# A change to a kernel

A Trainium2 kernel in raw Bass. Each change is traced through the code before it is run; then its result is given, and at the end why.

## The inputs

From the reference program:

~~~python
kernel_name = 'mk_adaln_ffn_d2_seqx_r4_2b4a86'
~~~

The reference program's inputs, by name, type and shape:

~~~text
x: float32 [2, 1024, 256]
fside_16xSxS_0: float32 [16, 1024, 1024]
cond_64: float32 [2, 64]
mask_BxS_bk0: bool [2, 1024]
L0_cond_g_in: float32 [256]
L0_cond_null_attn_bias: float32 [16]
L0_cond_Wq: float32 [256, 1024]
L0_cond_Wkv: float32 [256, 128]
L0_cond_Wo: float32 [1024, 256]
L0_cond_g_out: float32 [256]
L0_ffn_norm_weight: float32 [256]
L0_ffn_router_weight: float32 [16, 256]
L0_ffn_router_bias: float32 [16]
L0_ffn_fc1_weight: float32 [16, 1024, 256]
L0_ffn_fc1_bias: float32 [16, 1024]
L0_ffn_fc2_weight: float32 [16, 256, 1024]
L0_ffn_fc2_bias: float32 [16, 256]
L1_cond_wt: float32 [8, 256]
L1_cond_wg: float32 [8, 64]
L1_cond_w_gate: float32 [8, 256, 128]
L1_cond_w_up: float32 [8, 256, 128]
L1_cond_w_down: float32 [8, 128, 256]
L1_cond_sw_gate: float32 [256, 256]
L1_cond_sw_up: float32 [256, 256]
L1_cond_sw_down: float32 [256, 256]
L1_ffn_w_router: float32 [256, 8]
L1_ffn_w1: float32 [8, 256, 1024]
L1_ffn_b1: float32 [8, 1024]
L1_ffn_w2: float32 [8, 1024, 256]
L1_ffn_b2: float32 [8, 256]
~~~

## The kernel

This version passes the check below. Parts that the changes do not touch are left out, as marked.

~~~python
from contextlib import ExitStack
import concourse.bass as bass
from concourse import mybir
P = 128
F32 = mybir.dt.float32
I32 = mybir.dt.int32
U32 = mybir.dt.uint32
U8 = mybir.dt.uint8
F32R = mybir.dt.float32r
HIGH = -4096
ALU = mybir.AluOpType
ACT = mybir.ActivationFunctionType
AX = mybir.AxisListType.X
ds = bass.ds
B, N, D = 2, 1024, 256
KD = D // P
T = B * N // P
QT = N // P
H, DH = 16, 64
E0, F0 = 16, 1024
FC = F0 // P
CAP = B * N // E0
E1, M1 = 8, 128
EG = E1 + 2
# ... lines 25 to 30 stand in the diff
CW = B * N // CPE
assert CAP == P and F0 == 1024
def bcast(ap, n):
    return ap.unsqueeze(2).to_broadcast([ap.shape[0], ap.shape[1], n])
def repeat(ap, n):
    return ap.unsqueeze(1).to_broadcast([ap.shape[0], n, ap.shape[1]])
def done(n):
    return n + 1
def moe_kernel(nc, x, bias, cond, condT, mask, g_in, null_bias, wq, wkv, wo, g_out, norm_w, rw, rb,
               w1, b1, w2, b2, wt, wg, wgate, wup, wdown, wr, v1, c1, v2, c2, out, upto="end"):
    with ExitStack() as ctx:
        def sem(name):
            return ctx.enter_context(nc.semaphore(name))
        def sb(name, shape, dt=F32, into=ctx):
            return into.enter_context(nc.sbuf_tensor(name, shape, dt))
        def ps(name, shape, into):
            return into.enter_context(nc.psum_tensor(name, shape, F32))
        def dram(name, shape):
            return nc.dram_tensor(name, shape, F32, kind="Internal").ap()
# ... lines 50 to 56 stand in the diff
        w1_sb = sb("w1_sb", [P, RING, KD, F0])
        w2_sb = sb("w2_sb", [P, RING, FC, D])
        stats = sb("stats", [P, T, 6])
        mom = sb("mom", [P, 5, T])
        MEAN, VAR, RSTD, TMP, TMQ = range(5)
        gi = sb("gi", [P, 1], U32)
        si = sb("si", [P, 1], U32)
        held = sb("held", [P, 4])
        w_in = [sem(f"w_in{u}") for u in range(RING)]
        consts_done = sem("consts_done")
        x_in = sem("x_in")
        def load_expert(eng, w1t, w2t, e, u):
            eng.dma_start(w1_sb[:, u], w1t[e].rearrange("(k p) f -> p k f", p=P)).then_inc(w_in[u], 16)
            eng.dma_start(w2_sb[:, u], w2t[e].rearrange("(c p) d -> p c d", p=P)).then_inc(w_in[u], 16)
        def load_expert_at(eng, w1t, w2t, e, u):
            eng.dma_start(w1_sb[:, u], w1t[ds(e, 1)].rearrange("a (k p) f -> p (a k) f", p=P)).then_inc(w_in[u], 16)
            eng.dma_start(w2_sb[:, u], w2t[ds(e, 1)].rearrange("a (c p) d -> p (a c) d", p=P)).then_inc(w_in[u], 16)
        def held_here(pool, n):
            pool.tensor_tensor(held[:, n:n + 1], ones[:, 0:1], ones[:, 0:1], ALU.mult)
# ... lines 76 to 86 left out
        gtab = sb("gtab", [P, E0 + 1], into=mid)
# ... lines 88 to 90 left out
        wq_in, wo_in = sem("wq_in"), sem("wo_in")
# ... lines 92 to 120 left out
        with nc.Block() as block:
            @block.sync
            def _(sp):
# ... lines 124 to 141 left out
            def _(pool):
# ... lines 143 to 149 left out
                pool.affine_select(out=ident[:], in_=ident[:], compare_op=ALU.not_equal, fill=1.0, base=0,
                                   pattern=[[-1, P]], channel_multiplier=1).then_inc(consts_done, 1)
# ... lines 152 to 154 left out
                pool.affine_select(out=window[:], in_=window[:], compare_op=ALU.is_ge, fill=HIDE, base=N - P,
                                   pattern=[[-1, 2 * N - P]], channel_multiplier=1).then_inc(pool_step, 1)
            @block.vector
            def _(dve):
# ... lines 159 to 170 left out
        def live_tiles(eng, name, on_tile, on_keys=None, after=None):
# ... lines 172 to 202 left out
                def _(sp):
                    for s in (stats_done, xn_t, xn_kept, kv_kept):
                        sp.sem_inc(s, 1)
                    sp.wait_ge(acc0_zero, 16)
                @block.gpsimd
                def _(pool):
                    def tile(b, qt, n):
                        pool.wait_ge(xn_col, 2 * n + 2)
                        pool.tensor_tensor(held[:, 0:1], ones[:, 0:1], ones[:, 0:1], ALU.mult)
                        pool.tensor_copy(xnT[:, :, ds(b * N + qt * P, P)], xcol[:]).then_inc(xn_kept, 1)
                    live_tiles(pool, "pool_kv", tile)
# ... lines 214 to 216 left out
                    def link(ins):
                        steps[0] += 1
                        ins.then_inc(moments, 1)
                        dve.wait_ge(moments, steps[0])
# ... lines 221 to 286 left out
        with ExitStack() as ph:
# ... lines 288 to 315 left out
            KSTEP = 20
            NEGATED = (5, 9, 13, 16)
            FSTEP = 24
# ... lines 319 to 404 left out
                        def turn(g):
                            pe.wait_ge(p_ready, nk * 16 + 4 * g + 4)
                            if g == 0:
                                pe.wait_ge(q_done, nq + 2)
                            if g >= 2:
                                pe.wait_ge(pt_ready, nk * 4 + g - 1)
                            for i, h in enumerate(heads(g)):
                                ins = pe.transpose(pT[:, g % 2, i * P:(i + 1) * P], sc[:, h], ident[:])
                            ins.then_inc(t_done, 1)
# ... lines 414 to 434 left out
                    def columns(n):
                        act.wait_ge(row_turned, n + 1)
                        act.activation(col[:].rearrange("p k t -> p (k t)"), pT[:, 0, 0:D], ACT.Copy).then_inc(col_ready, 1)
# ... lines 438 to 608 left out
        with ExitStack() as picked:
# ... lines 610 to 629 left out
                earlier = sb("earlier", [P, P], into=ph)
# ... lines 631 to 689 left out
                        def link(ins):
                            put(ins)
                            dve.wait_ge(step, steps[0])
# ... lines 693 to 754 left out
                    def _(act):
                        act.wait_ge(soft, 2)
                        act.activation(lg[:], lg[:], ACT.Exp).then_inc(soft_exp, 1)
# ... lines 758 to 785 left out
            def expert_phase(tag, src, width, dst, out_width, gidx, sidx, gates, from_row, b1t, b2t, w1t, w2t,
                             experts, act_fn, counts):
                with ExitStack() as ph:
                    G = sb(tag + "G", [P, width + 1], into=ph)
# ... lines 790 to 792 left out
                    yg = sb(tag + "yg", [P, out_width], into=ph)
                    pX = ps(tag + "pX", [P, 512], ph)
                    pH = ps(tag + "pH", [P, 2, 512], ph)
                    pY = ps(tag + "pY", [P, 512], ph)
# ... lines 797 to 800 left out
                    def per_block(eng, name, body, begin=None):
# ... lines 802 to 808 left out
                        nblk, _ = counts
                        reg = eng.alloc_register(f"{tag}_{name}")
# ... lines 811 to 821 left out
                    with nc.Block() as block:
                        @block.sync
                        def _(sp):
# ... lines 825 to 835 left out
                        def _(pool):
                            def gather(j, n):
                                pool.tensor_copy(gi[:], gidx[:, ds(j, 1)] if not isinstance(j, int) else gidx[:, j:j + 1]).then_inc(gi_set, 1)
                                pool.wait_ge(gi_set, j + 1)
                                held_here(pool, 0)
                                pool.indirect_dma_start(G[:, 0:width], None, src, bass.IndirectOffsetOnAxis(ap=gi[:], axis=0)).then_inc(gathered, 16)
# ... lines 842 to 848 left out
                            def body(j, e, u):
# ... lines 850 to 860 left out
                                pool.indirect_dma_start(dst, bass.IndirectOffsetOnAxis(ap=si[:], axis=0), yg[:], None,
                                                        compute_op=ALU.add).then_inc(scattered, 16)
                            per_block(pool, "pool", body)
                        @block.tensor
                        def _(pe):
                            def turn(j):
                                pe.wait_ge(gathered, j * 16 + 16)
                                for k in range(KD):
                                    ins = pe.transpose(pX[:, k * P:(k + 1) * P], G[:, k * P:(k + 1) * P], ident[:])
                                ins.then_inc(turned, 1)
                            turn(0)
                            def begin(r, e, u):
                                pe.wait_ge(w_in[u], r * 32 + (w_round[0] + 1) * 32)
                            def body(j, e, u):
# ... lines 875 to 883 left out
                                for c in range(FC):
                                    pe.wait_ge(gelu_done, j * FC + c + 1)
                                    ins = pe.matmul(pY[:, 0:D], hT[:, c], w2_sb[:, u, c], start=(c == 0), stop=(c == FC - 1))
                                ins.then_inc(fc2_done, 1)
                            per_block(pe, "pe", body, begin)
                        @block.scalar
                        def _(act):
                            def body(j, e, u):
                                act.wait_ge(fc2_done, done(j))
                                for c in range(FC):
                                    if c % 4 == 0:
                                        act.wait_ge(fc1_done, j * 2 + c // 4 + 1)
                                    act.activation(hT[:, c], pH[:, c // 4, (c % 4) * P:(c % 4 + 1) * P], act_fn,
                                                   bias=b1t[:, ds(e, 1), c]).then_inc(gelu_done, 1)
                            per_block(act, "act", body)
                        @block.vector
                        def _(dve):
                            def column(j):
                                dve.wait_ge(turned, j + 1)
# ... lines 903 to 906 left out
                                dve.tensor_copy(XT[:].rearrange("p k t -> p (k t)"), pX[:, 0:D]).then_inc(xt_ready, 1)
                            dve.memset(G[:, width:width + 1], 0.0).then_inc(spare_set, 1)
                            dve.wait_ge(spare_set, 1)
                            column(0)
                            def body(j, e, u):
                                dve.wait_ge(fc1_done, j * 2 + 2)
                                column(j + 1)
                                dve.wait_ge(fc2_done, done(j + 1))
                                dve.wait_ge(yg_ready, done(j))
                                dve.tensor_tensor(yt[:], pY[:, 0:D], b2t[:, ds(e, 1)].rearrange("p a d -> p (a d)"), ALU.add).then_inc(y_read, 1)
                                dve.wait_ge(y_read, done(j + 1))
                                dve.wait_ge(scattered, j * 16 + 16)
                                gate = gates[:, ds(j, 1)]
                                if out_width > D:
                                    dve.tensor_scalar(yg[:, D:D + 1], gate, 1.0, None, ALU.mult)
                                dve.tensor_scalar(yg[:, 0:D], yt[:], gate, None, ALU.mult).then_inc(yg_ready, 1)
                            per_block(dve, "dve", body)
                    return gathered, scattered
            w_round = [0]
            expert_phase("m", table[0:B * N, :], ROW, acc0, D + 1, idx, idx, gtab, True, b1_sb, b2_sb, w1, w2,
                         E0, ACT.Gelu, None)
        if upto == "moe0":
# ... lines 929 to 935 stand in the diff
        best2 = sb("best2", [P, 2, T], into=late)
        red = sb("red", [P, 2, T], into=late)
# ... lines 938 to 945 stand in the diff
        x_high, x_split, x_kept = sem("x_high"), sem("x_split"), sem("x_kept")
        def softmax(dve, link, link_exp):
            link(dve.tensor_reduce(red[:, 0], lg[:], AX, ALU.max))
            link(dve.tensor_tensor(lg[:], lg[:], bcast(red[:, 0], E1), ALU.subtract))
# ... lines 950 to 952 left out
            link(dve.tensor_tensor(lg[:], lg[:], bcast(red[:, 1], E1), ALU.mult))
        def top_two(dve, link):
            for n in range(2):
                link(dve.tensor_reduce(best2[:, n], lg[:], AX, ALU.max))
                link(dve.tensor_tensor(scr[:], lg[:], bcast(best2[:, n], E1), ALU.is_equal))
                link(dve.tensor_tensor(scr[:], scr[:], repeat(rev[:], T), ALU.mult))
                link(dve.tensor_reduce(red[:, 0], scr[:], AX, ALU.max))
# ... lines 960 to 975 stand in the diff
            eng.dma_start(gw[:, u], wgate[one].rearrange("a (k p) m -> p (a k) m", p=P)).then_inc(cw_in[u], 16)
            eng.dma_start(uw[:, u], wup[one].rearrange("a (k p) m -> p (a k) m", p=P)).then_inc(cw_in[u], 16)
            eng.dma_start(dw[:, u], wdown[one].rearrange("a p d -> p (a d)")).then_inc(cw_in[u], 16)
        class Logits:
            def __init__(self, tag, ph, rows, router, banks, cond_bias=None, shared=None):
                self.rows, self.router, self.cond_bias = rows, router, cond_bias
                self.lT = shared.lT if shared else sb(tag + "lT", [E1, 2, CH], into=ph)
                self.pt = shared.pt if shared else ps(tag + "pt", [P, 2, KD, 512], ph)
                self.pl, self.pb = banks[:, 0:2], banks[:, 2]
                self.row_ready, self.turned, self.low_ready, self.high_ready, self.lg_done, self.lt_ready, self.back = [
                    sem(tag + n) for n in ("row_ready", "turned", "low_ready", "high_ready", "lg_done", "lt_ready", "back")]
# ... lines 987 to 1000 left out
            def tensor(self, pe, rows_are, logits_may, back_may):
                for c in range(NCH):
# ... lines 1003 to 1006 left out
                    for k in range(KD):
# ... lines 1008 to 1010 left out
                        ins.then_inc(self.turned, 1)
# ... lines 1012 to 1022 left out
            def scalar(self, act, between=None):
                def keep(c):
# ... lines 1025 to 1027 left out
                    bias = 0.0 if self.cond_bias is None else self.cond_bias[:, c * CH // N:c * CH // N + 1]
# ... lines 1029 to 1040 left out
        with ExitStack() as ph:
# ... lines 1042 to 1064 left out
            pY = low_banks[:].rearrange("p (a b) n -> p a b n", a=2)
# ... lines 1066 to 1090 left out
            def gated_tensor(pe):
# ... lines 1092 to 1105 left out
                def body(e, s, u, c, last):
# ... lines 1107 to 1127 left out
            def gated_scalar(act):
                def body(e, s, u, c, last):
                    if c == 2 and not (isinstance(e, int) and e == EG - 1):
                        act.wait_ge(w_high, 2 * e + 4)
                        gated_keep(act, 1 - u)
                    act.wait_ge(up_done, s + 1)
                    act.wait_ge(hid_ready, done(s))
                    act.activation(ga[:], pG[:, c % 2], ACT.Copy).then_inc(ga_ready, 1)
# ... lines 1136 to 1139 left out
            def gated_vector(dve):
                dve.wait_ge(x_kept, NCH)
                dve.wait_ge(x_split, NCH)
                dve.memset(xc[:], 0.0).then_inc(acc_done, 1)
                def hidden(s, at):
# ... lines 1145 to 1147 left out
                    dve.tensor_tensor(hid[:, at], lk[:], pU[:, at], ALU.mult).then_inc(hid_ready, 1)
                hidden(0, 0)
                def body(e, s, u, c, last):
                    if c == 1 and not (isinstance(e, int) and e == EG - 1):
                        dve.wait_ge(cw_in[1 - u], (s - (u * NCH + c)) * 6 + (48 if u == 0 else 96))
# ... lines 1153 to 1158 left out
                    for j in range(4):
                        t = 4 * c + j
                        ins = dve.scalar_tensor_tensor(xc[:, t], pY[:, c % 2, j // 2, (j % 2) * D:(j % 2 + 1) * D],
                                                       W[:, t, ds(e, 1)], xc[:, t], ALU.mult, ALU.add)
                    ins.then_inc(acc_done, 1)
                all_steps(dve, body)
            with nc.Block() as block:
                @block.sync
                def _(sp):
                    for s in (hid_ready, acc_done):
                        sp.sem_inc(s, 1)
                    sp.dma_start(wt_sb[:], wt).then_inc(f_in, 16)
                    sp.dma_start(wg_sb[:], wg).then_inc(f_in, 16)
                    sp.dma_start(cT[:], condT).then_inc(f_in, 16)
                    sp.dma_start(wr_sb[:], wr).then_inc(f_in, 16)
                    for c in range(NCH):
# ... lines 1175 to 1187 stand in the diff
                    sp.wait_ge(acc_done, done(STEPS + 1))
                    sp.dma_start(ytab.rearrange("(t p) d -> p t d", p=P), xc[:]).then_inc(y_out, 16)
                    sp.wait_ge(y_out, 16)
                @block.gpsimd
                def _(pool):
                    pool.iota(rev[:], pattern=[[-1, E1]], base=E1, channel_multiplier=0,
                              allow_small_or_imprecise_dtypes=True).then_inc(late_const, 1)
                    pool.memset(zpad[:], 0.0).then_inc(late_const, 1)
                    pool.memset(W[:, :, E1:EG], 1.0).then_inc(late_const, 1)
                    for c in range(NCH):
                        at = slice(CH * c, CH * c + CH)
                        pool.wait_ge(x_high, c + 1)
                        pool.tensor_tensor(xparts[:, 1, :, at], x1T[:, :, at], xhigh[:, :, at], ALU.subtract).then_inc(x_split, 1)
                    gated_pool(pool)
                @block.vector
                def _(dve):
                    steps = [0]
                    def link(ins):
                        steps[0] += 1
                        ins.then_inc(f_step, 1)
                        dve.wait_ge(f_step, steps[0])
                    def columns(c):
                        route.vector_half(dve, c)
                        dve.wait_ge(route.low_ready, c + 1)
                        dve.wait_ge(route.high_ready, c + 1)
                        at = slice(CH * c, CH * c + CH)
                        upper_bits(dve, xhigh[:, :, at], x1T[:, :, at]).then_inc(x_high, 1)
                    for c in range(NCH):
                        ts = slice(TC * c, TC * c + TC)
# ... lines 1217 to 1228 left out
                    dve.wait_ge(route.back, NCH)
# ... lines 1230 to 1244 left out
                    dve.wait_ge(second.back, NCH)
                    link(dve.tensor_copy(lg[:].rearrange("p t e -> p (t e)"), second.pb[:, 0:T * E1]))
                @block.scalar
                def _(act):
                    act.wait_ge(cond_done, 1)
                    act.activation(cond_bias[:], pc[0:E1, 0:B], ACT.Copy).then_inc(cond_kept, 1)
                    act.wait_ge(cond_kept, 1)
                    def keep_high(c):
                        at = slice(CH * c, CH * c + CH)
                        act.wait_ge(x_high, c + 1)
                        act.activation(xparts[:, 0, :, at], xhigh[:, :, at], ACT.Copy).then_inc(x_kept, 1)
                    route.scalar(act, lambda c: keep_high(c - 2) if c >= 2 else None)
                    act.wait_ge(f_step, 3 * NCH + 3)
                    act.activation(lg[:], lg[:], ACT.Exp, scale=0.5).then_inc(f_exp, 1)
# ... lines 1259 to 1261 left out
                    keep_high(3)
# ... lines 1263 to 1265 left out
                def _(pe):
                    pe.wait_ge(f_in, 64)
                    pe.matmul(pc[0:E1, 0:B], wg_sb[:], cT[:], start=True, stop=True).then_inc(cond_done, 1)
                    route.tensor(pe, lambda c: pe.wait_ge(route.row_ready, TC * c + TC), lambda: None, lambda: None)
                    gated_tensor(pe)
                    def sums_are(s):
                        pe.wait_ge(acc_done, done(s + 2))
                    second.tensor(pe, lambda c: sums_are(STEPS - NCH + c), lambda: sums_are(STEPS - 2),
# ... lines 1274 to 1303 stand in the diff
            (h_const, h_step, h_exp, counted, a_ready, a_used) = [sem(f"h_{n}") for n in (
# ... lines 1305 to 1329 stand in the diff
                    steps = [0]
                    def link(ins):
                        steps[0] += 1
                        ins.then_inc(h_step, 1)
# ... lines 1334 to 1340 stand in the diff
                    for n in range(4):
# ... lines 1342 to 1359 stand in the diff
                                           pP[:, 0:T * E1], ALU.add))
                    for n in range(2):
# ... lines 1362 to 1408 stand in the diff
            @block.sync
            def _(sp):
                sp.dma_start(out.rearrange("b n d -> (b n) d"), acc1[0:B * N, :]).then_inc(result_out, 16)
                sp.wait_ge(result_out, 16)
_OUTS = [((B, N, D), "float32")]
def kernel(**i):
# ... lines 1415 to 1417 left out
    halves = lambda w: w.reshape(D, 2, M1).transpose(1, 0, 2)
    cols = lambda w: w.reshape(KD, P, -1).transpose(1, 0, 2)
    laid = {
        "x": i["x"], "bias": i["fside_16xSxS_0"], "cond": i["cond_64"], "condT": i["cond_64"].T,
        "mask": i["mask_BxS_bk0"].reshape(1, B * N),
        "g_in": i["L0_cond_g_in"].reshape(KD, P).T, "null_bias": i["L0_cond_null_attn_bias"].reshape(1, H),
        "wq": i["L0_cond_Wq"], "wkv": i["L0_cond_Wkv"], "wo": i["L0_cond_Wo"],
        "g_out": i["L0_cond_g_out"].reshape(1, D), "norm_w": i["L0_ffn_norm_weight"].reshape(1, D),
        "rw": cols(np.asarray(i["L0_ffn_router_weight"]).T), "rb": i["L0_ffn_router_bias"].reshape(1, E0),
        "w1": i["L0_ffn_fc1_weight"].transpose(0, 2, 1), "b1": i["L0_ffn_fc1_bias"].reshape(E0, FC, P).transpose(2, 0, 1),
        "w2": i["L0_ffn_fc2_weight"].transpose(0, 2, 1), "b2": i["L0_ffn_fc2_bias"].reshape(1, E0 * D),
        "wt": cols(np.asarray(i["L1_cond_wt"]).T), "wg": i["L1_cond_wg"].T,
        "wgate": np.concatenate([i["L1_cond_w_gate"], halves(i["L1_cond_sw_gate"])]),
        "wup": np.concatenate([i["L1_cond_w_up"], halves(i["L1_cond_sw_up"])]),
# ... lines 1432 to 1438 stand in the diff
    for name, a in laid.items():
        a = np.ascontiguousarray(a)
        arrays[f"in_{name}"] = a
# ... lines 1442 to 1447 left out
~~~

## The check

Each version is built for the chip and then run in the instruction-level simulator with its race detector on. The run must end, and the outputs must be finite and agree with the reference within bounds. A version can fail by a data race, a semaphore race, a deadlock, NaN or inf, wrong values, a read of memory that it has not written, or a refusal by the build. The simulator fills memory that was never written with NaN and refuses most reads of bytes that still belong to an earlier tile.

## Change 1, to the kernel above

~~~diff
--- before.py
+++ after.py
@@ -25,6 +25,12 @@
 BLK = 2 * B * N // P + E1
 ROW = D + E0
 RING = 4
+SUB = 96
+NSUB = 3
+WIDE = SUB * NSUB
+WBLK = 2 * B * N // WIDE + E1
+WCOLS = NSUB * (WBLK + 3)
+ROUND = 12582912.0
 EPS = 1e-5
 HIDE = -1e38
 CPE = P // E0
@@ -50,7 +56,7 @@
         table = dram("table", (B * N + P, ROW))
         acc0 = dram("acc0", (B * N, D + 1))
         ytab = dram("ytab", (B * N, D))
-        acc1 = dram("acc1", (B * N + P, D))
+        acc1 = dram("acc1", (B * N + WIDE, D))
         x_sb = sb("x_sb", [P, T, D])
         ident = sb("ident", [P, P])
         ones = sb("ones", [P, P])
@@ -929,7 +935,6 @@
             return
         mid.close()
         late = ctx.enter_context(ExitStack())
-        xc = sb("xc", [P, T, D], into=late)
         W = sb("W", [P, T, EG], into=late)
         lg = sb("lg2", [P, T, E1], into=late)
         oh = sb("oh", [P, 2, T, E1], into=late)
@@ -938,8 +943,10 @@
         scr = sb("scr", [P, T, E1], into=late)
         rev = sb("rev", [P, E1], into=late)
         c1_sb = sb("c1_sb", [P, E1, FC], into=late)
-        c2_sb = sb("c2_sb", [P, E1, D], into=late)
+        c2_sb = sb("c2_sb", [P, E1, KD], into=late)
         zpad = sb("zpad", [P, D], into=late)
+        dense = ctx.enter_context(ExitStack())
+        xc = sb("xc", [P, T, D], into=dense)
         late_const = sem("late_const")
         c_late = sem("c_late")
         acc1_set = sem("acc1_set")
@@ -960,16 +967,16 @@
                 link(dve.tensor_tensor(oh[:, n], scr[:], bcast(red[:, 0], E1), ALU.is_equal))
                 if n == 0:
                     link(dve.scalar_tensor_tensor(lg[:], oh[:, 0], -4.0, lg[:], ALU.mult, ALU.add))
-        x1T = sb("x1T", [P, KD, B * N], into=late)
-        xparts = sb("xparts", [P, 2, KD, B * N], F32R, into=late)
+        x1T = sb("x1T", [P, KD, B * N], into=dense)
+        xparts = sb("xparts", [P, 2, KD, B * N], F32R, into=dense)
         NCH, CH = 4, 512
         STEPS = EG * NCH
         TC = CH // P
         def upper_bits(eng, part, whole):
             return eng.tensor_scalar(part.bitcast(I32), whole.bitcast(I32), HIGH, None, ALU.bitwise_and)
-        gw = sb("gw", [P, 2, KD, M1], into=late)
-        uw = sb("uw", [P, 2, KD, M1], into=late)
-        dw = sb("dw", [P, 2, D], into=late)
+        gw = sb("gw", [P, 2, KD, M1], into=dense)
+        uw = sb("uw", [P, 2, KD, M1], into=dense)
+        dw = sb("dw", [P, 2, D], into=dense)
         cw_in = [sem(f"cw_in{u}") for u in range(2)]
         def load_gated(eng, e, u):
             one = ds(e, 1)
@@ -1175,13 +1182,14 @@
                         sp.dma_start(sums[:, TC * c:TC * c + TC],
                                      acc0[CH * c:CH * (c + 1), :].rearrange("(t p) d -> p t d", p=P)).then_inc(sums_in[c], 16)
                     sp.dma_start(c1_sb[:], c1).then_inc(c_late, 16)
-                    sp.dma_start(c2_sb[:].rearrange("p e d -> p (e d)"), c2.partition_broadcast(P)).then_inc(c_late, 16)
+                    sp.dma_start(c2_sb[:], c2).then_inc(c_late, 16)
                     for u in range(2):
                         load_gated(sp, u, u)
                     sp.wait_ge(route.row_ready, T)
                     sp.dma_start(acc1[0:B * N, :].rearrange("(t p) d -> p t d", p=P), x_sb[:]).then_inc(acc1_set, 16)
                     sp.wait_ge(late_const, 2)
-                    sp.dma_start(acc1[B * N:B * N + P, :], zpad[:]).then_inc(acc1_set, 16)
+                    sp.dma_start(acc1[B * N:B * N + WIDE, :].rearrange("(s p) d -> p s d", p=SUB),
+                                 repeat(zpad[0:SUB], NSUB)).then_inc(acc1_set, 16)
                     sp.wait_ge(f_in, 64)
                     sp.wait_ge(c_late, 32)
                     gated_sync(sp)
@@ -1274,30 +1282,48 @@
                                   lambda: sums_are(STEPS - 1))
         if upto == "y":
             return
-        COLS = BLK + 2
-        gtab = sb("gates2", [P, COLS], into=late)
-        gidx = sb("gidx", [P, COLS], U32, into=late)
-        sidx = sb("sidx", [P, COLS], U32, into=late)
+        dense.close()
+        w1h = sb("w1h", [P, 2, KD, F0], F32R, into=late)
+        w1l = sb("w1l", [P, 2, KD, F0], F32R, into=late)
+        w2h = sb("w2h", [P, 2, FC, D], F32R, into=late)
+        w2l = sb("w2l", [P, 2, FC, D], F32R, into=late)
+        w_hi, w_lo = sem("w_hi"), sem("w_lo")
+        W_ROUND = E0 // RING
+        def keep_high(act, e):
+            act.wait_ge(w_in[e % RING], 32 * (W_ROUND + 1 + e // RING))
+            act.activation(w1h[:, e % 2].rearrange("p k f -> p (k f)"),
+                           w1_sb[:, e % RING].rearrange("p k f -> p (k f)"), ACT.Copy).then_inc(w_hi, 1)
+            act.activation(w2h[:, e % 2].rearrange("p c d -> p (c d)"),
+                           w2_sb[:, e % RING].rearrange("p c d -> p (c d)"), ACT.Copy).then_inc(w_hi, 1)
+        def low_first(dve, e):
+            dve.wait_ge(w_hi, 2 * e + 1)
+            dve.tensor_tensor(w1l[:, e % 2].rearrange("p k f -> p (k f)"), w1_sb[:, e % RING].rearrange("p k f -> p (k f)"),
+                              w1h[:, e % 2].rearrange("p k f -> p (k f)"), ALU.subtract).then_inc(w_lo, 1)
+        def low_second(dve, e):
+            dve.wait_ge(w_hi, 2 * e + 2)
+            dve.tensor_tensor(w2l[:, e % 2].rearrange("p c d -> p (c d)"), w2_sb[:, e % RING].rearrange("p c d -> p (c d)"),
+                              w2h[:, e % 2].rearrange("p c d -> p (c d)"), ALU.subtract).then_inc(w_lo, 1)
+        COLS = WCOLS
+        gtab = sb("gates2", [SUB, COLS], into=late)
+        gidx = sb("gidx", [SUB, COLS], U32, into=late)
+        sidx = sb("sidx", [SUB, COLS], U32, into=late)
         nblk = sb("nblk", [1, E1], I32, into=late)
-        ends = sb("ends", [1, E1], I32, into=late)
         with ExitStack() as ph:
             before = sb("before", [P, P], into=ph)
-            zeros = sb("zeros", [P, P], into=ph)
             lane = sb("lane", [P, P], into=ph)
             token = sb("token", [P, T], into=ph)
-            spare = sb("spare", [P, 1], into=ph)
+            spare = sb("spare", [SUB, COLS], into=ph)
             M = sb("M", [P, T, E1], into=ph)
             tot = sb("tot", [P, 2, T, E1], into=ph)
             slot = sb("slot", [P, T, E1], into=ph)
             blocks = sb("blocks", [P, 4, E1], into=ph)
-            blocksi = sb("blocksi", [P, 2, E1], I32, into=ph)
             at = sb("at", [P, 2, T], into=ph)
-            ati = sb("ati", [P, 2, 2, T], I32, into=ph)
             lanes = sb("lanes", [P, 2, T], into=ph)
             block_of = sb("block_of", [P, 2, T], into=ph)
-            A = sb("A", [P, T, 2, P], into=ph)
+            A = sb("A", [P, T, 2, SUB], into=ph)
             Bv = sb("Bv", [P, T, 2, 3, COLS], into=ph)
-            empty = sb("empty", [P, COLS], into=ph)
+            empty = sb("empty", [SUB, COLS], into=ph)
+            tok1 = sb("tok1", [SUB, COLS], into=ph)
             pP = ps("h_pP", [P, 512], ph)
             pQ = ps("h_pQ", [P, 512], ph)
             pM = ps("h_pM", [P, 512], ph)
@@ -1305,25 +1331,24 @@
                 "const", "step", "exp", "counted", "a_ready", "a_used")]
             m_ready = sem("h_m_ready")
             b_ready = sem("h_b_ready")
+            g_ready = sem("h_g_ready")
             with nc.Block() as block:
                 @block.gpsimd
                 def _(pool):
                     pool.iota(lane[:], pattern=[[1, P]], base=0, channel_multiplier=0,
                               allow_small_or_imprecise_dtypes=True).then_inc(h_const, 1)
-                    pool.iota(token[:], pattern=[[P, T]], base=0, channel_multiplier=1,
+                    pool.iota(token[:], pattern=[[P, T]], base=1, channel_multiplier=1,
                               allow_small_or_imprecise_dtypes=True).then_inc(h_const, 1)
-                    pool.iota(spare[:], pattern=[[0, 1]], base=B * N, channel_multiplier=1,
+                    pool.iota(spare[:], pattern=[[0, COLS // NSUB], [SUB, NSUB]], base=B * N, channel_multiplier=1,
                               allow_small_or_imprecise_dtypes=True).then_inc(h_const, 1)
-                    pool.memset(zeros[:], 0.0).then_inc(h_const, 1)
                     pool.affine_select(out=before[:], in_=ones[:], compare_op=ALU.is_ge, fill=0.0, base=-1,
                                        pattern=[[1, P]], channel_multiplier=-1).then_inc(h_const, 1)
-                    pool.wait_ge(h_const, 5)
+                    pool.wait_ge(h_const, 4)
                     for c in range(NCH):
                         ts = slice(TC * c, TC * c + TC)
                         for n in range(2):
                             pool.wait_ge(b_ready, 2 * c + n + 1)
-                            pool.tensor_tensor(Bv[:, ts, n, 0], Bv[:, ts, n, 2], bcast(token[:, ts], COLS), ALU.mult)
-                            pool.tensor_tensor(Bv[:, ts, n, 1], Bv[:, ts, n, 2], bcast(best2[:, n, ts], COLS),
+                            pool.tensor_tensor(Bv[:, ts, n, 0], Bv[:, ts, n, 2], bcast(token[:, ts], COLS),
                                                ALU.mult).then_inc(a_ready, 1)
                 @block.vector
                 def _(dve):
@@ -1334,7 +1359,7 @@
                         dve.wait_ge(h_step, steps[0])
                     softmax(dve, link, lambda: dve.wait_ge(h_exp, 1))
                     top_two(dve, link)
-                    dve.wait_ge(h_const, 5)
+                    dve.wait_ge(h_const, 4)
                     dve.tensor_tensor(M[:], oh[:, 0], oh[:, 1], ALU.add).then_inc(m_ready, 1)
                     dve.wait_ge(counted, 1)
                     link(dve.tensor_copy(tot[:, 0].rearrange("p t e -> p (t e)"), pQ[:, 0:T * E1]))
@@ -1342,18 +1367,16 @@
                         a, b, w = n % 2, (n + 1) % 2, 1 << n
                         link(dve.tensor_copy(tot[:, b, 0:w], tot[:, a, 0:w]))
                         link(dve.tensor_tensor(tot[:, b, w:T], tot[:, a, w:T], tot[:, a, 0:T - w], ALU.add))
-                    link(dve.tensor_scalar(blocksi[:, 0], tot[:, 0, T - 1], float(P - 1), None, ALU.add))
-                    link(dve.tensor_scalar(blocksi[:, 1], blocksi[:, 0], 7, None, ALU.arith_shift_right))
-                    link(dve.tensor_copy(blocks[:, 0], blocksi[:, 1]))
+                    link(dve.tensor_scalar(blocks[:, 0], tot[:, 0, T - 1], 1.0 / WIDE, 0.5 - 0.5 / WIDE, ALU.mult, ALU.add))
+                    link(dve.tensor_scalar(blocks[:, 0], blocks[:, 0], ROUND, ROUND, ALU.add, ALU.subtract))
                     link(dve.tensor_copy(blocks[:, 3], blocks[:, 0]))
                     for n in range(3):
                         a, b, w = (0, 1, 2)[n], (1, 2, 0)[n], 1 << n
                         link(dve.tensor_copy(blocks[:, b, 0:w], blocks[:, a, 0:w]))
                         link(dve.tensor_tensor(blocks[:, b, w:E1], blocks[:, a, w:E1], blocks[:, a, 0:E1 - w], ALU.add))
                     link(dve.tensor_copy(nblk[:], blocks[0:1, 3]))
-                    link(dve.tensor_copy(ends[:], blocks[0:1, 0]))
                     link(dve.tensor_tensor(blocks[:, 3], blocks[:, 0], blocks[:, 3], ALU.subtract))
-                    link(dve.tensor_scalar(blocks[:, 3], blocks[:, 3], float(P), None, ALU.mult))
+                    link(dve.tensor_scalar(blocks[:, 3], blocks[:, 3], float(WIDE), float(WIDE), ALU.mult, ALU.add))
                     link(dve.tensor_copy(slot[:, 0], blocks[:, 3]))
                     link(dve.tensor_tensor(slot[:, 1:T], tot[:, 0, 0:T - 1], repeat(blocks[:, 3], T - 1), ALU.add))
                     link(dve.tensor_tensor(slot[:].rearrange("p t e -> p (t e)"), slot[:].rearrange("p t e -> p (t e)"),
@@ -1362,47 +1385,220 @@
                         ins = dve.tensor_tensor(oh[:, n], slot[:], oh[:, n], ALU.mult)
                     link(ins)
                     link(dve.tensor_reduce(at[:], oh[:], AX, ALU.add))
-                    link(dve.tensor_copy(ati[:, 0], at[:]))
-                    link(dve.tensor_scalar(ati[:, 1], ati[:, 0], P - 1, None, ALU.bitwise_and))
-                    link(dve.tensor_copy(lanes[:], ati[:, 1]))
-                    link(dve.tensor_scalar(ati[:, 1], ati[:, 0], 7, None, ALU.arith_shift_right))
-                    link(dve.tensor_copy(block_of[:], ati[:, 1]))
+                    link(dve.tensor_scalar(block_of[:], at[:], 1.0 / SUB, 0.5 / SUB - 0.5, ALU.mult, ALU.add))
+                    link(dve.tensor_scalar(block_of[:], block_of[:], ROUND, ROUND, ALU.add, ALU.subtract))
+                    link(dve.scalar_tensor_tensor(lanes[:], block_of[:], -float(SUB), at[:], ALU.mult, ALU.add))
                     cols = lane[:, 0:COLS]
                     for c in range(NCH):
                         ts = slice(TC * c, TC * c + TC)
                         for n in range(2):
-                            dve.tensor_tensor(A[:, ts, n], repeat(lane[:], TC), bcast(lanes[:, n, ts], P), ALU.is_equal)
+                            dve.tensor_tensor(A[:, ts, n], repeat(lane[:, 0:SUB], TC), bcast(lanes[:, n, ts], SUB), ALU.is_equal)
                             dve.tensor_tensor(Bv[:, ts, n, 2], repeat(cols, TC), bcast(block_of[:, n, ts], COLS),
                                               ALU.is_equal).then_inc(b_ready, 1)
                     dve.wait_ge(a_used, 1)
-                    link(dve.tensor_copy(gidx[:], pM[:, 0:COLS]))
-                    link(dve.tensor_copy(gtab[:], pM[:, COLS:2 * COLS]))
-                    link(dve.tensor_scalar(empty[:], pM[:, 2 * COLS:3 * COLS], -1.0, 1.0, ALU.mult, ALU.add))
-                    link(dve.tensor_scalar(empty[:], empty[:], spare[:, 0:1], None, ALU.mult))
-                    link(dve.tensor_tensor(sidx[:], empty[:], pM[:, 0:COLS], ALU.add))
+                    link(dve.tensor_scalar(tok1[:], pM[0:SUB, 0:COLS], 1.0, 0.0, ALU.subtract, ALU.max))
+                    dve.tensor_copy(gidx[:], tok1[:])
+                    link(dve.tensor_scalar(empty[:], pM[0:SUB, 0:COLS], 0.0, None, ALU.is_equal))
+                    link(dve.tensor_tensor(empty[:], empty[:], spare[:], ALU.mult))
+                    link(dve.tensor_tensor(sidx[:], empty[:], tok1[:], ALU.add))
+                    link(dve.tensor_copy(gtab[:], pM[0:SUB, COLS:2 * COLS]))
                 @block.scalar
                 def _(act):
                     act.wait_ge(h_step, 2)
                     act.activation(lg[:], lg[:], ACT.Exp).then_inc(h_exp, 1)
+                    keep_high(act, 0)
+                    for c in range(NCH):
+                        for n in range(2):
+                            act.wait_ge(b_ready, 2 * c + n + 1)
+                            for t in range(TC * c, TC * c + TC):
+                                ins = act.activation(Bv[:, t, n, 1], Bv[:, t, n, 2], ACT.Copy, scale=best2[:, n, t:t + 1])
+                            ins.then_inc(g_ready, 1)
                 @block.tensor
                 def _(pe):
-                    pe.wait_ge(h_const, 5)
+                    pe.wait_ge(h_const, 4)
                     pe.wait_ge(m_ready, 1)
                     pe.matmul(pP[:, 0:T * E1], before[:], M[:].rearrange("p t e -> p (t e)"), start=True, stop=True)
                     pe.matmul(pQ[:, 0:T * E1], ones[:], M[:].rearrange("p t e -> p (t e)"), start=True, stop=True).then_inc(counted, 1)
-                    pe.matmul(pM[:, 0:P], zeros[:], zeros[:], start=True, stop=False)
                     for t in range(T):
                         if t % TC == 0:
                             pe.wait_ge(a_ready, 2 * (t // TC) + 2)
+                            pe.wait_ge(g_ready, 2 * (t // TC) + 2)
                         for n in range(2):
-                            pe.matmul(pM[:, 0:3 * COLS], A[:, t, n], Bv[:, t, n].rearrange("p v c -> p (v c)"),
-                                      start=False, stop=False)
-                    pe.matmul(pM[:, 0:P], zeros[:], zeros[:], start=False, stop=True).then_inc(a_used, 1)
+                            ins = pe.matmul(pM[0:SUB, 0:2 * COLS], A[:, t, n], Bv[:, t, n, 0:2].rearrange("p v c -> p (v c)"),
+                                            start=(t == 0 and n == 0), stop=(t == T - 1 and n == 1))
+                    ins.then_inc(a_used, 1)
         if upto == "route1":
             return
-        w_round[0] = E0 // RING
-        expert_phase("n", ytab, D, acc1, D, gidx, sidx, gtab, False, c1_sb, c2_sb, v1, v2,
-                     E1, ACT.Gelu_apprx_tanh, (nblk, ends))
+        with ExitStack() as ph:
+            G = sb("nG", [SUB, NSUB, D], into=ph)
+            xh = sb("nxh", [P, KD, WIDE], F32R, into=ph)
+            xl = sb("nxl", [P, KD, WIDE], F32R, into=ph)
+            h = sb("nh", [P, FC, WIDE], into=ph)
+            hh = sb("nhh", [P, FC, WIDE], F32R, into=ph)
+            hl = sb("nhl", [P, FC, WIDE], F32R, into=ph)
+            yT = sb("nyT", [P, KD, WIDE], into=ph)
+            yg = sb("nyg", [SUB, NSUB, D], into=ph)
+            gi3 = sb("gi3", [SUB, NSUB], U32, into=ph)
+            si3 = sb("si3", [SUB, NSUB], U32, into=ph)
+            pX = ps("npX", [P, 2, 512], ph)
+            pH = ps("npH", [P, 4, 512], ph)
+            pY = ps("npY", [P, 2, 512], ph)
+            (gathered, turned, xh_ready, x_ready, fc1_done, gelu_done, hh_ready, h_ready, fc2_done, y_biased, y_turned,
+             yg_ready, scattered, gi_set, si_set, y_zero) = [sem(f"n_{n}") for n in (
+                 "gathered", "turned", "xh_ready", "x_ready", "fc1_done", "gelu_done", "hh_ready", "h_ready", "fc2_done",
+                 "y_biased", "y_turned", "yg_ready", "scattered", "gi_set", "si_set", "y_zero")]
+            def per_block(eng, name, body, begin=None):
+                reg = eng.alloc_register(f"n_{name}")
+                eng.reg_mov(reg, 0)
+                for e in range(E1):
+                    if begin:
+                        begin(eng.snap(reg), e)
+                    n = eng.value_load(nblk[0:1, e:e + 1], min_val=0, max_val=WBLK)
+                    with eng.If(n > 0):
+                        with eng.Fori(0, n):
+                            body(eng.snap(reg), e)
+                            eng.reg_add(reg, reg, 1)
+                return eng.snap(reg)
+            with nc.Block() as block:
+                @block.sync
+                def _(sp):
+                    sp.sem_inc(gelu_done, FC)
+                    for s in (fc2_done, y_biased):
+                        sp.sem_inc(s, 1)
+                    for e in range(E1 - RING):
+                        sp.wait_ge(w_lo, 2 * e + 2)
+                        load_expert(sp, v1, v2, e + RING, e)
+                @block.gpsimd
+                def _(pool):
+                    def gather(j):
+                        pool.tensor_copy(gi3[:], gidx[:, ds((j + 1) * NSUB, NSUB)] if not isinstance(j, int)
+                                         else gidx[:, (j + 1) * NSUB:(j + 2) * NSUB]).then_inc(gi_set, 1)
+                        pool.wait_ge(gi_set, j + 1)
+                        held_here(pool, 0)
+                        for s in range(NSUB):
+                            pool.indirect_dma_start(G[:, s], None, ytab, bass.IndirectOffsetOnAxis(ap=gi3[:, s:s + 1], axis=0)).then_inc(gathered, 16)
+                    def scatter(j):
+                        pool.wait_ge(scattered, j * (16 * NSUB) + 16)
+                        held_here(pool, 2)
+                        pool.tensor_copy(si3[:], sidx[:, ds(j * NSUB, NSUB)]).then_inc(si_set, 1)
+                        pool.wait_ge(yg_ready, j + 1)
+                        pool.wait_ge(si_set, j + 1)
+                        held_here(pool, 3)
+                        for s in range(NSUB):
+                            pool.indirect_dma_start(acc1, bass.IndirectOffsetOnAxis(ap=si3[:, s:s + 1], axis=0), yg[:, s], None,
+                                                    compute_op=ALU.add).then_inc(scattered, 16)
+                    gather(0)
+                    pool.dma_start(held[:, 1:2], ones[:, 0:1]).then_inc(scattered, 16)
+                    pool.wait_ge(scattered, 16)
+                    pool.wait_ge(turned, 1)
+                    pool.wait_ge(gathered, 16 * NSUB)
+                    gather(1)
+                    def body(j, e):
+                        scatter(j)
+                        pool.wait_ge(turned, j + 2)
+                        pool.wait_ge(gathered, j * (16 * NSUB) + 32 * NSUB)
+                        held_here(pool, 1)
+                        gather(j + 2)
+                    scatter(per_block(pool, "pool", body))
+                @block.tensor
+                def _(pe):
+                    def turn(j):
+                        pe.wait_ge(gathered, j * (16 * NSUB) + 16 * NSUB)
+                        for k in range(KD):
+                            for s in range(NSUB):
+                                ins = pe.transpose(pX[:, k, s * SUB:(s + 1) * SUB], G[:, s, k * P:(k + 1) * P],
+                                                   ident[0:SUB, 0:SUB])
+                        ins.then_inc(turned, 1)
+                    def turn_back(j):
+                        pe.wait_ge(y_biased, j + 1)
+                        for s in range(NSUB):
+                            for k in range(KD):
+                                ins = pe.transpose(pX[0:SUB, s // 2, (s % 2) * D + k * P:(s % 2) * D + (k + 1) * P],
+                                                   yT[:, k, s * SUB:(s + 1) * SUB], ident[:])
+                        ins.then_inc(y_turned, 1)
+                    pe.wait_ge(y_zero, 1)
+                    turn(0)
+                    def begin(j, e):
+                        pe.wait_ge(w_hi, 2 * e + 2)
+                        pe.wait_ge(w_lo, 2 * e + 2)
+                    def body(j, e):
+                        u = e % 2
+                        pe.wait_ge(x_ready, j + 1)
+                        for c in range(FC):
+                            if c == FC // 2:
+                                turn_back(j)
+                            pe.wait_ge(gelu_done, j * FC + c + 5)
+                            for k in range(KD):
+                                at = slice(c * P, (c + 1) * P)
+                                pe.matmul(pH[:, c % 4, 0:WIDE], w1l[:, u, k, at], xh[:, k], start=(k == 0), stop=False)
+                                pe.matmul(pH[:, c % 4, 0:WIDE], w1h[:, u, k, at], xl[:, k], start=False, stop=False)
+                                ins = pe.matmul(pH[:, c % 4, 0:WIDE], w1h[:, u, k, at], xh[:, k], start=False, stop=(k == KD - 1))
+                            ins.then_inc(fc1_done, 1)
+                        pe.wait_ge(yg_ready, j + 1)
+                        turn(j + 1)
+                        for c in range(FC):
+                            if c % 2 == 0:
+                                pe.wait_ge(h_ready, j * (FC // 2) + c // 2 + 1)
+                            for k in range(KD):
+                                at = slice(k * P, (k + 1) * P)
+                                pe.matmul(pY[:, k, 0:WIDE], w2l[:, u, c, at], hh[:, c], start=(c == 0), stop=False)
+                                pe.matmul(pY[:, k, 0:WIDE], w2h[:, u, c, at], hl[:, c], start=False, stop=False)
+                                ins = pe.matmul(pY[:, k, 0:WIDE], w2h[:, u, c, at], hh[:, c], start=False, stop=(c == FC - 1))
+                        ins.then_inc(fc2_done, 1)
+                    total = per_block(pe, "pe", body, begin)
+                    pe.wait_ge(x_ready, total + 1)
+                    turn_back(total)
+                @block.scalar
+                def _(act):
+                    def columns(j):
+                        act.wait_ge(turned, j + 1)
+                        act.activation(xh[:], pX[:, :, 0:WIDE], ACT.Copy).then_inc(xh_ready, 1)
+                    columns(0)
+                    def begin(j, e):
+                        if e + 1 < E1:
+                            act.wait_ge(fc2_done, j + 1)
+                            keep_high(act, e + 1)
+                    def body(j, e):
+                        for c in range(FC):
+                            act.wait_ge(fc1_done, j * FC + c + 1)
+                            act.activation(h[:, c], pH[:, c % 4, 0:WIDE], ACT.Gelu_apprx_tanh,
+                                           bias=c1_sb[:, e, c:c + 1]).then_inc(gelu_done, 1)
+                        columns(j + 1)
+                        act.wait_ge(fc2_done, j + 2)
+                        act.activation(yT[:, 0], pY[:, 0, 0:WIDE], ACT.Identity, bias=c2_sb[:, e, 0:1])
+                        act.activation(yT[:, 1], pY[:, 1, 0:WIDE], ACT.Identity, bias=c2_sb[:, e, 1:2]).then_inc(y_biased, 1)
+                    per_block(act, "act", body, begin)
+                @block.vector
+                def _(dve):
+                    def columns(j):
+                        dve.wait_ge(xh_ready, j + 1)
+                        dve.tensor_tensor(xl[:], pX[:, :, 0:WIDE], xh[:], ALU.subtract).then_inc(x_ready, 1)
+                    def gated(j):
+                        dve.wait_ge(y_turned, j + 1)
+                        dve.wait_ge(scattered, j * (16 * NSUB) + 16)
+                        for s in range(NSUB):
+                            ins = dve.tensor_scalar(yg[:, s], pX[0:SUB, s // 2, (s % 2) * D:(s % 2 + 1) * D],
+                                                    gtab[:, ds(j * NSUB + s, 1)], None, ALU.mult)
+                        ins.then_inc(yg_ready, 1)
+                    dve.memset(yT[:], 0.0).then_inc(y_zero, 1)
+                    low_first(dve, 0)
+                    columns(0)
+                    low_second(dve, 0)
+                    def begin(j, e):
+                        if e + 1 < E1:
+                            low_first(dve, e + 1)
+                            low_second(dve, e + 1)
+                    def body(j, e):
+                        for p in range(FC // 2):
+                            if p == FC // 4:
+                                gated(j)
+                            two = slice(2 * p, 2 * p + 2)
+                            dve.wait_ge(gelu_done, j * FC + 2 * p + 2 + FC)
+                            dve.tensor_copy(hh[:, two], h[:, two]).then_inc(hh_ready, 1)
+                            dve.wait_ge(hh_ready, j * (FC // 2) + p + 1)
+                            dve.tensor_tensor(hl[:, two], h[:, two], hh[:, two], ALU.subtract).then_inc(h_ready, 1)
+                        columns(j + 1)
+                    gated(per_block(dve, "dve", body, begin))
         late.close()
         result_out = sem("result_out")
         with nc.Block() as block:
@@ -1432,7 +1628,7 @@
         "wdown": np.concatenate([i["L1_cond_w_down"], i["L1_cond_sw_down"].reshape(2, M1, D)]),
         "wr": cols(i["L1_ffn_w_router"]), "v1": i["L1_ffn_w1"],
         "c1": i["L1_ffn_b1"].reshape(E1, FC, P).transpose(2, 0, 1),
-        "v2": i["L1_ffn_w2"], "c2": i["L1_ffn_b2"].reshape(1, E1 * D),
+        "v2": i["L1_ffn_w2"], "c2": i["L1_ffn_b2"].reshape(E1, KD, P).transpose(2, 0, 1),
     }
     nc = bacc.Bacc("TRN2", target_bir_lowering=False, num_devices=1)
     arrays, args = {}, []
~~~

### Trace

1. Hunks in order.
 - Constants: SUB=96, NSUB=3, WIDE=288, WBLK=4096//288+8=22, WCOLS=75, ROUND=1.5·2^23. acc1 grows to 2336 rows.
 - xc, x1T, xparts, gw, uw, dw move to `dense`. c2_sb becomes [P,8,2], with the host layout changed to match.
 - The spare rows of acc1 are zeroed in three groups of 96.
 - `dense.close()` is followed by w1h/w1l/w2h/w2l, keep_high, low_first, low_second and 75-column tables.
 - Routing: base-1 tokens, float rounding, gates on ScalarE with g_ready, h_const 4, and pM reduced to [96,150] without the zero matmuls.
 - The last expert phase becomes a new 288-wide block with f32r splits and eight PSUM banks.

2. Space. Base: x_sb 16384, ident and ones 1024, w1_sb and w2_sb 65536, small tiles about 800. Late tiles take about 4.3 KB, the splits 4·16384=65536, and the tables about 930. Routing adds Bv 28800, A 12288 and about 4.5 KB, giving roughly 200 KB decimal against about 212,800 bytes. The expert phase adds about 41 KB, which is less. PSUM: 2+4+2=8 banks, which fits exactly.

3. Does float rounding give exact integers? For tot=288q+r the value is q+(r-0.5)/288+0.5. r=0 gives q+0.498, so q; r=1 gives q+0.502, so q+1; r=287 gives q+1.495, so q+1. For at=96q+r, q+(r+0.5)/96-0.5 stays within 0.495 of q. `lanes = -96*block_of + at` is exact. Total blocks are at most floor((4096+8·287)/288)=22.

4. Column limits. Slots carry a +WIDE offset, so real columns begin at 3. The last gather is `gather(j+2)` with j=21, reading columns (23+1)·3..75, inside 75. Empty slots hold pM=0, so tok1=0 (a legal row) and sidx=2048+p+96s ≤ 2335, inside acc1. The spare pattern is 25·3=75 elements written into a [96,75] tile; the counts agree.

5. pM: the t=0,n=0 matmul has start=True over all 150 columns and 96 partitions, and the rest accumulate. Dropping the zero matmuls leaves every used element covered. Bv[...,0] is guarded by a_ready 2c+2, Bv[...,1] by g_ready 2c+2, and both wait on b_ready. A is written before the instruction carrying b_ready on the strict-FIFO VectorE queue. h_const: iota, iota, iota, affine_select = 4, matching every wait.

6. Weights. keep_high(0) waits w_in[0] ≥ 32·5=160. The old PE begin with w_round=4 waited for 160 too. The lines issuing the first v1/v2 loads are not printed, so nothing is concluded there. Sync reloads slot e after w_lo 2e+2, which follows both w_hi and w_lo reads of that slot; expert 4 then waits for 192, which is 160+32. Overwriting w1h[(e+1)%2] waits `fc2_done, j+1`; with one seed increment that means block j-1 is finished. The w_lo buffers follow through w_hi.

7. First block, j=0. gelu_done is seeded with 8. fc1 c=0..3 need 5..8; c=4 needs 9, which is the gelu of c=0, so bank 0 is free. `turn_back(0)` waits y_biased 1 (seed), and yT was zeroed before `pe.wait_ge(y_zero, 1)`. It writes pX only after `x_ready, 1`, which follows ScalarE's read. DVE `gated(0)` waits y_turned 1 and scattered 16 (the dummy DMA), and yg_ready 1 lets PE run `turn(1)`. ScalarE columns(1) waits turned 2. No cycle: DVE gates before p=2, and it needs only fc1 c=0..3 for p=0,1.

8. Middle block, j=5. h is overwritten after fc1_done of block 5, which PE issues after block 4's h_ready waits, so DVE has finished reading. hh/hl rewrites wait for gelu_done of block 5, after PE's block-4 fc2 matmuls. pY is rewritten after y_biased 6, meaning both Identity reads of block 4 are done. yT is rewritten after fc2_done 7, behind turn_back(5) in PE order. pH banks rotate by four.

9. Pool. gather(j+2) is issued after turned j+2 and gathered 48j+96, so G and gi3 are free. Each gathered wait is a full total with no later gather outstanding. scatter(j) waits 48j+16, as does gated(j) before rewriting yg. Could the three scatters in flight collide? One block belongs to one expert, so its tokens differ, and spares differ by 96s; the accumulating DMAs name disjoint rows. A detector treating an indirect write as the whole tensor could object, and the Trainium skill does not say how that is judged.

10. Last trip. PE waits `x_ready, total+1`, turns back, DVE gates, and pool scatters block total-1. Nothing printed waits for scattered (total+1)·48+16 before sync reads acc1 into out. The Trainium skill's page on DMA says only the full semaphore count proves landing. Whether Block exit drains pool DMAs is not printed. The old phase likewise shows no trailing wait after `per_block(pool, "pool", body)`, but its sync lines 825-835 are unseen. The acc1_set wait is likewise unseen. This remains open as the main risk of a data race.

11. Precision. h+l pairs use three products, dropping only low·low. Both matmul operands are F32R, produced by instructions writing F32R; the free size 288 is even. Even if the write did not round, the residual would be zero and the error small, in the last layer only.

12. Operands. The transposes use ident[0:96,0:96] for a 96-partition input and the full ident for yT; outputs stay within a bank (for yT, s=0,1 in bank 0, s=2 in bank 1). All two-input DVE operations start at partition 0. The c2 layout [P,8,2] matches `bias=c2_sb[:, e, k]`, with D on partitions in yT.

13. Weighing. No printed line yields a certain fault: counts, banks and columns agree on first, middle and last trips. The riskiest access is the final read of acc1 after an unwaited scatter, which only the block boundary closes, and its working is not printed. The riskiest new SBUF write, yg, is closed by `dve.wait_ge(scattered, j * (16 * NSUB) + 16)`. A pass is forecast, with a data race next.

Verdict before the run: it passes the check (chance of passing: 62 in 100).

### Result

The version passed the check. It also gave the right result on a Trainium2 chip.

## Why change 1 passed

A near version failed with a data race:

~~~text
PsumBankConflict: PSUM bank conflict (core 0): PE WRITE(npX) and the earlier DVE READ(npX) both use PSUM bank 0, partitions 0-31, and nothing orders them: the earlier instruction is DVE instruction #1080 and engine PE is only synchronized with DVE instructions through #1079.
Prior Instruction I-8415 : DVE TensorTensor wait:S[n_xh_ready]>=R[DVE_tmp_8412] out=[dt.float32r@nxl_set:[[576, 128], [1, 576]]] in=[dt.float32@npX_set:[[1024, 128], [512, 2], [1, 288]], dt.float32r@nxh_set:[[576, 128], [1, 576]]] op=AluOpType.subtract  update:S[n_x_ready]++1
[cut]
~~~

From that version to this one:

~~~diff
--- before.py
+++ after.py
@@ -1546,5 +1546,7 @@
                                 ins = pe.matmul(pY[:, k, 0:WIDE], w2h[:, u, c, at], hh[:, c], start=False, stop=(c == FC - 1))
                         ins.then_inc(fc2_done, 1)
-                    turn_back(per_block(pe, "pe", body, begin))
+                    total = per_block(pe, "pe", body, begin)
+                    pe.wait_ge(x_ready, total + 1)
+                    turn_back(total)
                 @block.scalar
                 def _(act):
~~~

The weak place is the last reuse of `pX`. `columns(j + 1)` on VectorE reads `pX[:, :, 0:WIDE]` to form `xl`, and `turn_back` then overwrites the same two banks. Inside `body`, `pe.wait_ge(x_ready, j + 1)` stands before `turn_back(j)`. After the loops no body runs, so that wait must be repeated, and `pe.wait_ge(x_ready, total + 1)` does so.

The other waits do not cover this read. `turn_back(total)` waits `y_biased` total+1, which is the seed plus one per block. ScalarE raises it after its own `columns` copy, but the VectorE subtract follows `xh_ready` independently. The last `h_ready` that TensorE waits for precedes that subtract.

The near version had only `turn_back(per_block(pe, "pe", body, begin))`. Its message names the pair: a PE write of `npX`, and DVE instruction #1080 (I-8415), a subtract into `nxl` that raises `n_x_ready`. PE is synchronized only through #1079, likely the last `hl` subtract. The three lines that replace it keep the same `turn_back` and add exactly the missing wait.

The deciding rule is in the message and in the Trainium skill's PSUM page: two engines on one bank and quadrant must be ordered, reads included. The near version on a chip: not run.

The trace in hindsight. The forecast was right. Step 7 gave only part of the `x_ready` reason for the first trip: it named ScalarE's read of `pX`, which is true, but not the VectorE subtract, the read on which the near version failed. Step 10 carried it to the last with "PE waits `x_ready, total+1`, turns back", though it did not say which read that wait protects. Step 13 named a different riskiest access. Step 10's doubt about the unwaited scatter before `acc1` is read rested on unprinted Block behaviour and left-out lines; the pass shows the checker accepts it, and the chip run gave the right result without proving an order. Step 9's doubt about indirect writes is settled for the checker in the same way. Step 6 left the first weight loads unseen.

To carry over. When a software-pipelined loop gets a hand-written tail, list the waits at the top of the body that guarded the tail's buffers and check that each is repeated with the final count, for every engine that reads the PSUM bank.
